# A change to a kernel

A Trainium2 kernel in raw Bass. Each change is traced through the code before it is run; then its result is given, and at the end why.

## The inputs

From the reference program:

~~~python
kernel_name = 'mk_adaln_d2_jaxref_r8_8c9f8e'
~~~

The reference program's inputs, by name, type and shape:

~~~text
L0_attn_x: float32 [8, 512, 128]
L0_attn_Wc_down: float32 [128, 64]
L0_attn_Wq_up: float32 [64, 128]
L0_attn_Wkv_up: float32 [64, 16]
L0_attn_Wc_proj: float32 [128, 128]
L0_ffn_Wr: float32 [128, 8]
L0_ffn_W1: float32 [8, 128, 512]
L0_ffn_b1: float32 [8, 512]
L0_ffn_W2: float32 [8, 512, 128]
L0_ffn_b2: float32 [8, 128]
L0_c: float32 [8, 128]
L0_wmod: float32 [128, 768]
L1_attn_W_qkv: float32 [128, 384]
L1_attn_ln_gamma: float32 [8]
L1_attn_ln_beta: float32 [8]
L1_attn_W_proj: float32 [128, 128]
L1_attn_b_proj: float32 [128]
L1_ffn_W_r: float32 [128, 128]
L1_ffn_W_k: float32 [128, 128]
L1_ffn_W_v: float32 [128, 128]
L1_ffn_mu_r: float32 [128]
L1_ffn_mu_k: float32 [128]
L1_c: float32 [8, 128]
L1_wmod: float32 [128, 768]
~~~

## The kernel

This version passes the check below. Parts that the changes do not touch are left out, as marked.

~~~python
from contextlib import ExitStack
import concourse.bass as bass
from concourse import mybir
F32 = mybir.dt.float32
BF16 = mybir.dt.bfloat16
I32 = mybir.dt.int32
ALU = mybir.AluOpType
ACT = mybir.ActivationFunctionType
AX_X = mybir.AxisListType.X
P = 128
NB, T, D = 8, 512, 128
NT = T // P
NTILE = NB * NT
NH, DH = 16, 8
LAT = 64
NE, DI = 8, 512
CAP = 1024
NC_DI = DI // P
NS = CAP // P
ROW = D + NE
EPS = 1e-5
BIG = 1.0e30
PARTS = 3
NPR = PARTS * PARTS * DH
KR = 96
KM = KR + PARTS
QB = 3
NSTEP = 10
STEPS = [(g, i) for g in range(NT) for i in range(g + 1)]
W1WIN = 64
# ... lines 31 to 48 stand in the diff
    for k, c in enumerate(cost):
        s, x = divmod(min(int(acc / sum(cost) * n), n - 1), SLOTS)
        if s < HEAD_STEPS:
            out[NSTEP - HEAD_STEPS + s, x].append((2, k))
        else:
            out[s - HEAD_STEPS, x].append((1, k))
        acc += c
    return out
PLACES = spread_groups()
CHUNKS = [[k for x in range(SLOTS) for k in PLACES[s, x]] for s in range(NSTEP)]
class Shared:
    pass
class Misc:
    def __init__(self, order, banks):
        self.banks = banks
        self.index = {u: k for k, u in enumerate(order)}
# ... lines 65 to 84 left out
    ctx = ExitStack()
    with ctx:
        program(nc, ctx, ins, out)
def program(nc, ctx, ins, out):
    def sb(name, shape, dt=F32):
        return ctx.enter_context(nc.sbuf_tensor(name, shape, dt))
    def sem(name):
        return ctx.enter_context(nc.semaphore(name))
    mid = ExitStack()
    a0 = ExitStack()
    def sbm(name, shape, dt=F32):
        return mid.enter_context(nc.sbuf_tensor(name, shape, dt))
    def sb0(name, shape, dt=F32):
        return a0.enter_context(nc.sbuf_tensor(name, shape, dt))
    def dram(name, shape, dt):
# ... lines 100 to 106 stand in the diff
    d_tab = dram("d_tab", [NB * T, ROW], F32)
    d_hT = dram("d_hT", [D, NB * T], F32)
    d_acc = dram("d_acc", [NB * T, D], F32)
    bank = [a0.enter_context(nc.psum_tensor(f"bank{i}", [P, 512], F32)) for i in range(4)]
    ps_s = [a0.enter_context(nc.psum_tensor(f"ps_s{i}", [P, 1024], F32)) for i in range(2)]
    ps_mx, ps_y, ps_misc = bank[0:2], bank[2], bank[3]
    X = sb("X", [P, NTILE, D])
    ident = sb("ident", [P, P])
    identb = sb("identb", [P, P], BF16)
    maskT = sb("maskT", [P, P], BF16)
    neghalf = sb("neghalf", [P, NT])
    onehot = sb("onehot", [NB, NB, P])
    modT = sb("modT", [P, 2, NCH, NB])
    modR = sb("modR", [NB, 2, NCH * D])
    zrow = sb("zrow", [P, D])
# ... lines 122 to 124 left out
    GG = sb("GG", [P, NB, D])
    WPG = sb("WPG", [P, NB, D])
    WVG = sb("WVG", [P, NB, D])
    BPG = sb("BPG", [P, NB, D])
    m1 = sb("m1", [P, 2])
    gmean = sb("gmean", [P, 2 * NH])
    w_qkv = sb("w_qkv", [P, 3 * D])
    w_proj = sb("w_proj", [P, D])
    b_proj = sb("b_proj", [P, D])
    w_cm = sb("w_cm", [P, 3, D])
    mu = sb("mu", [P, 2])
    gamma = sb("gamma", [P, 1])
    beta = sb("beta", [P, 1])
    SC = sbm("SC", [P, NE, NTILE])
    w1 = sbm("w1", [P, NE, DI])
# ... lines 140 to 145 stand in the diff
    wmod = sb0("wmod", [P, 2, NCH * D])
    gtmp = sb0("gtmp", [NB, 2, 2, D])
    w_down = sb0("w_down", [P, LAT])
    w_q = sb0("w_q", [LAT, D])
    w_kv = sb0("w_kv", [LAT, 2 * DH])
    w_cp = sb0("w_cp", [P, D])
    w_r = sb0("w_r", [P, NE])
    Q = [sb0(f"Q{i}", [P, NH, T], BF16) for i in range(QB)]
    K = [sb0(f"K{i}", [P, T], BF16) for i in range(QB)]
    VE = [sb0(f"VE{i}", [P, NT, 32]) for i in range(QB)]
    PR = [sb0(f"PR{i}", [P, 4, 512]) for i in range(2)]
    MX = [sb0(f"MX{i}", [P, 64]) for i in range(2)]
    stat = sb0("stat", [P, NT, 6])
    mv = [sb0(f"mv{i}", [P, NT, 2]) for i in range(2)]
    ve = sb0("ve", [P, NT])
# ... lines 161 to 165 left out
    qs = sb0("qs", [P, PARTS, T], BF16)
    qr = sb0("qr", [P, T])
    ks = sb0("ks", [P, PARTS, P], BF16)
    kr = sb0("kr", [P, P])
    ms = sb0("ms", [64, PARTS, P], BF16)
# ... lines 171 to 173 left out
    lc = sb0("lc", [P, NH * T // P])
    rc = sb0("rc", [P, NH * T // P])
    rl = sb0("rl", [P, T])
    yn = sb0("yn", [P, T])
    wg = sb0("wg", [P, D])
    cb = [sb0(f"cb{i}", [P, 3, D]) for i in range(2)]
    stat2 = sb0("stat2", [P, NT, 6])
    mv2 = sb0("mv2", [P, NT, 2])
    ve2 = sb0("ve2", [P, NT])
    rs2 = sb0("rs2", [P, NT])
    xn2 = sb0("xn2", [P, NT, D])
    tab = sb0("tab", [P, NT, ROW])
    h2T = sb0("h2T", [P, T])
    lgm = sb0("lgm", [P, NT])
    lge = sb0("lge", [P, NT, NE])
    lgx = sb0("lgx", [P, NT, NE])
    lgs = sb0("lgs", [P, NT])
    lgr = sb0("lgr", [P, NT])
# ... lines 192 to 197 stand in the diff
    s_downT, s_downT_cp, s_fold, s_fold_cp = (sem("w_down_transposed"), sem("w_down_copied"), sem("w_folded"),
                                              sem("w_fold_copied"))
    s_mod_e, s_silu, s_modps, s_modR = sem("mod_exp"), sem("silu_ready"), sem("mod_ps_full"), sem("mod_rows_done")
    names = ["sT_full", "exp_done", "pv_done", "mx_full", "red_done", "misc_full", "misc_free",
             "mv_rdy", "xn_rdy", "q1_rdy", "q2_rdy", "q3_rdy", "k1_rdy", "k2_rdy", "k3_rdy",
             "m_rdy", "y_ev", "rc_rdy", "yn_rdy", "wg_rdy", "mv2_rdy", "xn2_rdy", "h2_rdy", "lgx_rdy", "tab_rdy"]
    S = {n: sem("a0_" + n) for n in names}
    dnames = ["q_st0", "q_st1", "k_st0", "k_st1", "q_in0", "q_in1", "m_st", "m_in0", "m_in1", "y_st0", "y_st1",
              "yt_in", "lc_in", "r_st", "rl_in", "h_st", "tab_st", "cb_st", "cb_in0", "cb_in1"]
    DS = {n: sem("a0_" + n) for n in dnames}
    s_dve, s_pool = sem("dve_chain"), sem("pool_chain")
    tl_pe, tl_dve, tl_rs = sem("a0_last_pe"), sem("a0_last_dve"), sem("a0_last_rstd")
    tab7 = BPG[:, :, :].rearrange("p b d -> p (b d)")[:, 0:NT * ROW].rearrange("p (i f) -> p i f", f=ROW)
    SCh = WPG[:, 0:2, :].rearrange("p h (e x) -> p h e x", x=P // NE)
    hT7 = GG[:, 0:NT, :].rearrange("p i d -> p (i d)")
# ... lines 213 to 219 left out
    def per_head(name):
        return bass.AP(ins[name].tensor, 0, [[0, NH], [1, DH], [1, 1]])
    late_weights = [
        (w_qkv[:, :], ins["L1_attn_W_qkv"]), (w_proj[:, :], ins["L1_attn_W_proj"]),
        (b_proj[:, :], bass.AP(ins["L1_attn_b_proj"].tensor, 0, [[0, P], [1, D]])),
# ... lines 225 to 240 left out
    def bc(ap, shape):
        return ap.to_broadcast(shape)
    def tensor_part(pe):
        pe.wait_ge(s_wqkv, 16 * len(qkv_weights))
        pe.wait_ge(s_eye, 1)
# ... lines 246 to 267 left out
        def scores_T(b, s, half):
# ... lines 269 to 276 left out
            for hh in range(2):
                hg = 2 * half + hh
                last = nc.tensor.matmul(ps_s[half][:, 512 * hh:512 * hh + 512], K[b % QB][0:KM, P * i:P * i + P],
                                        Q[b % QB][0:KM, 4 * hg:4 * hg + 4, P * g:P * g + P],
                                        start=True, stop=(i < g), skip_group_check=(i == g))
            if i == g:
                for c in range(2):
                    part = ps_s[half][:, 512 * c:512 * c + 512].rearrange("p (h q) -> p h q", q=P)
                    eye = bc(identb[64 * c:64 * c + 64, 64 * c:64 * c + 64].unsqueeze(1), [64, 4, 64])
                    for turn in range(2):
                        o = 64 * (c ^ turn)
                        last = nc.tensor.matmul(part[:, :, o:o + 64], (maskT, maskX)[turn][64 * c:64 * c + 64, :], eye,
                                                start=False, stop=(turn == 1), tile_position=(64 * c, 0),
                                                skip_group_check=True)
            last.then_inc(S["sT_full"], 1)
        def values(t, part):
            b, s = divmod(t, NSTEP)
            g, i = STEPS[s]
            if part == 1:
                return
            pe.wait_ge(S["exp_done"], 2 * t + 2)
            if s == 0:
                pe.wait_ge(S["misc_free"], M0.full(("v", b)))
            if i == 0 and NT * b + g >= 1:
                pe.wait_ge(S["y_ev"], NT * b + g)
            for j in range(4):
                last = nc.tensor.matmul(ps_y[32 * j:32 * j + 32, :], VE[b % QB][:, i, :], PR[t % 2][:, j, :],
                                        start=(i == 0), stop=(i == g), tile_position=(0, 32 * j))
            last.then_inc(S["pv_done"], 1)
        def maxima(n, groups):
            for o, k in groups:
# ... lines 308 to 326 stand in the diff
            if kind == "hT":
                pe.wait_ge(S["xn_rdy"], b + 1)
                for i in range(NT):
                    last = nc.tensor.transpose(m[:, P * i:P * i + P], xn[:, i, :], ident[:, :])
            elif kind == "q":
                last = nc.tensor.matmul(m[:, :], w_fold[:, 0:D], hT[:, :], start=True, stop=True)
            elif kind == "k":
                pe.wait_ge(S["misc_free"], M0.full(("hT", b)))
                if b == 0:
                    pe.wait_ge(s_fold_cp, 1)
                for i in range(NT):
                    last = nc.tensor.matmul(m[32 * i:32 * i + DH, 0:P], w_fold[:, D:D + DH], hT[:, P * i:P * i + P],
                                            start=True, stop=True, tile_position=(0, 32 * i))
            elif kind == "v":
                for i in range(NT):
                    last = nc.tensor.matmul(m[:, DH * i:DH * i + DH], hT[:, P * i:P * i + P],
                                            w_fold[:, D + DH:D + 2 * DH], start=True, stop=True)
            elif kind == "m":
                pe.wait_ge(S["red_done"], NGRP * (b + 1))
                last = nc.tensor.transpose(m[0:64, 0:P], MX[b % 2][:, :], ident[:, :])
# ... lines 347 to 395 left out
        for n in range(-LEAD, NB + TAIL):
            for s in range(NSTEP):
# ... lines 398 to 413 left out
                if n == LB and s in (2, 4, 7):
                    last_rows_T((2, 4, 7).index(s), ps_mx[0])
                if n == LB and s == 8:
                    last_outputs_T(0, ps_mx[1], 3)
                if n == LB and s == 9:
                    last_project(0, ps_mx[0], 4)
                if n == NB and s == 0:
                    last_rows_T(3, ps_misc)
                    last_h_T(0, ps_mx[1], 6)
                    last_outputs_T(1, ps_misc, 7)
                    last_logits(0, ps_mx[0], 8)
# ... lines 425 to 428 left out
    def scalar_part(act):
# ... lines 430 to 437 left out
        def misc(kind, b):
# ... lines 439 to 445 left out
            elif kind == "q":
                full((kind, b))
                if b >= 1:
                    act.wait_ge(DS[f"q_st{(b - 1) % 2}"], 16 * PARTS * ((b - 1) // 2 + 1))
# ... lines 450 to 494 left out
    def vector_part(dve):
        def lk(ins):
            link(dve, s_dve, ins)
        nc.vector.memset(neghalf[:, :], -0.5)
        nc.vector.memset(zrow[:, :], 0.0)
        for v in VE:
            nc.vector.memset(v[:, :, :], 0.0)
        lk(nc.vector.memset(K[0][:, :].bitcast(F32), 0.0))
        for v in VE:
            nc.vector.memset(v[:, :, DH:DH + 1], 1.0)
        lk(nc.vector.memset(K[0][KR:KM, :], -1.0))
        dve.wait_ge(s_mod_e, 1)
        lk(nc.vector.tensor_scalar_add(sT_e[:, :, :], sT_e[:, :, :], 1.0))
        lk(nc.vector.reciprocal(siluT[:, :, :], sT_e[:, :, :]))
        nc.vector.tensor_tensor(siluT[:, :, :], siluT[:, :, :], cT[:, :, :], ALU.mult).then_inc(s_silu, 1)
        def modulation_columns():
# ... lines 511 to 516 stand in the diff
            for k in K[1:]:
                lk(nc.vector.memset(k[KR:KM, :], -1.0))
        def modulation_rows():
            dve.wait_ge(s_modps, 2)
            lk(nc.vector.tensor_copy(modT[:, 1, :, :].rearrange("p c b -> p (c b)"), ps_y[:, 2 * NB:(2 + NCH) * NB]))
            for c in (1, 4):
                lk(nc.vector.tensor_scalar_add(modT[:, 1, c, :], modT[:, 1, c, :], 1.0))
            for l in range(2):
                lk(nc.vector.tensor_copy(modR[:, l, :].rearrange("b (h f) -> b h f", h=2),
                                         ps_s[l][0:NB, :].rearrange("b (h f) -> b h f", h=2)[:, :, 0:384]))
            gates = modR[:, :, :].rearrange("b l (h r) -> b l h r", h=2)[:, :, :, 2 * D:3 * D]
            for l in range(2):
                lk(nc.vector.tensor_scalar(gtmp[:, l, :, :], gates[:, l, :, :], 0.0, 2.0, ALU.is_ge, ALU.mult))
                lk(nc.vector.scalar_tensor_tensor(gates[:, l, :, :], gtmp[:, l, :, :], -1.0, gates[:, l, :, :],
                                                  ALU.add, ALU.mult))
                lk(nc.vector.tensor_scalar(gates[:, l, :, :], gates[:, l, :, :], 0.25, None, ALU.max))
# ... lines 533 to 546 left out
        def misc(kind, b):
# ... lines 548 to 550 left out
                if b >= 1:
                    dve.wait_ge(S["q3_rdy"], b)
                nc.vector.tensor_tensor(qr[:, :], m[:, :], qs[:, 0, :], ALU.subtract).then_inc(S["misc_free"], 1)
                free((kind, b))
                nc.vector.tensor_copy(qs[:, 1, :], qr[:, :]).then_inc(S["q2_rdy"], 1)
            elif kind == "k":
                dve.wait_ge(S["k1_rdy"], b + 1)
                if b >= 1:
                    dve.wait_ge(S["k3_rdy"], b)
                nc.vector.tensor_tensor(kr[:, :], m[:, 0:P], ks[:, 0, :], ALU.subtract).then_inc(S["misc_free"], 1)
                free((kind, b))
                nc.vector.tensor_copy(ks[:, 1, :], kr[:, :]).then_inc(S["k2_rdy"], 1)
            elif kind == "v":
                full((kind, b))
                nc.vector.tensor_copy(VE[b % QB][:, :, 0:DH],
                                      m[:, 0:NT * DH].rearrange("p (i d) -> p i d", d=DH)).then_inc(S["misc_free"], 1)
# ... lines 567 to 573 stand in the diff
                lk(nc.vector.tensor_copy(ms[:, 1, :], mr[:, :]))
                nc.vector.tensor_tensor(ms[:, 2, :], mr[:, :], ms[:, 1, :], ALU.subtract).then_inc(S["m_rdy"], 1)
            elif kind == "pj":
                full((kind, b))
                nc.vector.tensor_tensor(X[:, NT * b:NT * b + NT, :], X[:, NT * b:NT * b + NT, :],
                                        m[:, :].rearrange("p (i d) -> p i d", i=NT), ALU.add).then_inc(S["misc_free"], 1)
            elif kind == "lg":
                full((kind, b))
                lg = m[:, 0:NT * NE].rearrange("p (i e) -> p i e", i=NT)
                lk(nc.vector.tensor_reduce(lgm[:, :], lg, AX_X, ALU.max))
                if b >= 1:
                    dve.wait_ge(S["lgx_rdy"], b)
                nc.vector.tensor_tensor(lge[:, :, :], lg, bc(lgm[:, :].unsqueeze(2), [P, NT, NE]),
                                        ALU.subtract).then_inc(S["misc_free"], 1)
            elif kind == "h2" and b >= LB - 2:
                full((kind, b))
                dve.wait_ge(DS["h_st"], 16 * b)
                nc.vector.tensor_copy(h2T[:, :], m[:, :]).then_inc(S["misc_free"], 1)
        def gates(b, lo, hi, out_):
# ... lines 593 to 597 left out
            lk(nc.vector.tensor_tensor(out_[:, lo:hi, D:ROW], lgx[:, lo:hi, :],
                                       bc(lgr[:, lo:hi].unsqueeze(2), [P, hi - lo, NE]), ALU.mult))
# ... lines 600 to 613 left out
        def last_rows(g, bank_, done):
# ... lines 615 to 618 left out
            nc.vector.tensor_tensor(yrows[:, g, :].rearrange("p (j l d) -> p l j d", j=4, l=4), v4[:, :, :, 0:DH],
                                    bc(r4.unsqueeze(3), [P, 4, 4, DH]), ALU.mult).then_inc(tl_dve, 1)
# ... lines 621 to 639 left out
            shifted(LB, *TILES[k], tab7).then_inc(tl_dve, 1)
        def last_logits(k, bank_, done):
            lo, hi = TILES[k]
            dve.wait_ge(tl_pe, done)
            lg = bank_[:, NE * lo:NE * hi].rearrange("p (i e) -> p i e", e=NE)
            lk(nc.vector.tensor_reduce(lgm[:, lo:hi], lg, AX_X, ALU.max))
            if k == 0:
                dve.wait_ge(S["lgx_rdy"], LB)
            nc.vector.tensor_tensor(lge[:, lo:hi, :], lg, bc(lgm[:, lo:hi].unsqueeze(2), [P, hi - lo, NE]),
                                    ALU.subtract).then_inc(tl_dve, 1)
        def last_gates(k):
            lo, hi = TILES[k]
            gates(LB, lo, hi, tab7).then_inc(tl_dve, 1)
        for n in range(-LEAD, NB + TAIL):
            for s in range(NSTEP):
# ... lines 655 to 669 stand in the diff
                    dve.wait_ge(s_x[min(b, 2)], 16 if b < 2 else 16 * (NB - 2))
                    norm_stats(X[:, NT * b:NT * b + NT, :], stat, mv[b % 2], S["mv_rdy"])
                    if b == 0:
                        modulation_columns()
                b = n - 2
                if 0 <= b < LB - 1 and s == 0:
                    dve.wait_ge(S["misc_free"], M0.full(("pj", b)))
                    if b >= 1:
                        dve.wait_ge(S["xn2_rdy"], b)
                    norm_stats(X[:, NT * b:NT * b + NT, :], stat2, mv2, S["mv2_rdy"])
                b = n - 1
                if 0 <= b < LB and s == 1:
                    dve.wait_ge(DS[f"cb_in{b % 2}"], 16 * (b // 2 + 1))
                    nc.vector.tensor_tensor(wg[:, :], cb[b % 2][:, 0, :], w_cp[:, :], ALU.mult).then_inc(S["wg_rdy"], 1)
                if 0 <= b < LB and s == 3:
# ... lines 685 to 690 left out
                if n == LB and s in (2, 4, 7):
                    last_rows((2, 4, 7).index(s), ps_mx[0], (2, 4, 7).index(s) + 1)
# ... lines 693 to 708 left out
                if n == LB and s == 8:
                    last_copy(hT, ps_mx[1], 0, 4)
                if n == LB and s == 9:
                    dve.wait_ge(S["h2_rdy"], LB)
                    last_add(0, ps_mx[0], 5)
                if n == NB and s == 0:
                    gates(LB - 1, 0, NT, tab).then_inc(S["tab_rdy"], 1)
                    last_h(0)
                    last_rows(3, ps_misc, 6)
                    dve.wait_ge(S["misc_full"], M0.full(("lg", LB - 1)))
                    last_copy(hT7, ps_mx[1], 0, 7)
                    last_copy(hT, ps_misc, 1, 8)
                    last_logits(0, ps_mx[0], 9)
                    last_add(1, ps_misc, 10)
                    last_gates(0)
                    last_h(1)
                    last_copy(hT7, ps_misc, 1, 11)
# ... lines 726 to 731 stand in the diff
                if 0 <= b < LB - 2 and s == 9:
                    gates(b, 0, NT, tab).then_inc(S["tab_rdy"], 1)
        barrier(dve, 1)
    def gpsimd_part(pool):
        def lk(ins):
            link(pool, s_pool, ins)
        lk(nc.gpsimd.memset(ident[:, :], 0.0))
        lk(nc.gpsimd.affine_select(out=ident[:, :], in_=ident[:, :], compare_op=ALU.not_equal, fill=1.0, base=0,
                                   pattern=[[-1, P]], channel_multiplier=1))
        lk(nc.gpsimd.memset(identb[:, :], 0.0))
        lk(nc.gpsimd.affine_select(out=identb[:, :], in_=identb[:, :], compare_op=ALU.not_equal, fill=1.0, base=0,
                                   pattern=[[-1, P]], channel_multiplier=1))
        lk(nc.gpsimd.memset(maskT[:, :], 0.0))
        lk(nc.gpsimd.affine_select(out=maskT[:, :], in_=maskT[:, :], compare_op=ALU.is_ge, fill=-BIG, base=0,
                                   pattern=[[-1, P]], channel_multiplier=1))
# ... lines 747 to 750 left out
        nc.gpsimd.drain().then_inc(s_eye, 1)
# ... lines 752 to 778 left out
        for n in range(-LEAD, NB + TAIL):
            for s in range(NSTEP):
                b = n + 2
                if 0 <= b < NB and s == 0:
                    pool.wait_ge(S["mv_rdy"], b + 1)
                    lk(nc.gpsimd.tensor_scalar(ve[:, :], mv[b % 2][:, :, 1], EPS, None, ALU.add))
                    lk(nc.gpsimd.tensor_tensor(rs[b % 2][:, :], ve[:, :], neghalf[:, :], ALU.pow))
                    if b >= 1:
                        pool.wait_ge(S["misc_full"], M0.full(("hT", b - 1)))
                    norm_apply(xn, X[:, NT * b:NT * b + NT, :], mv[b % 2], rs[b % 2], S["xn_rdy"])
                    if b == 0:
                        lk(nc.gpsimd.memset(onehot[:, :, :], 0.0))
                        lk(nc.gpsimd.affine_select(out=onehot[:, :, :], in_=onehot[:, :, :], compare_op=ALU.not_equal, fill=1.0,
                                                   base=0, pattern=[[-1, NB], [0, P]], channel_multiplier=1))
                        clear(Q[0])
                if 0 <= b < NB and s == 3:
                    pool.wait_ge(S["k2_rdy"], b + 1)
                    nc.gpsimd.tensor_tensor(ks[:, 2, :], kr[:, :], ks[:, 1, :], ALU.subtract).then_inc(S["k3_rdy"], 1)
                if 0 <= b < NB and s == 4:
                    pool.wait_ge(S["q2_rdy"], b + 1)
                    nc.gpsimd.tensor_tensor(qs[:, 2, :], qr[:, :], qs[:, 1, :], ALU.subtract).then_inc(S["q3_rdy"], 1)
                    if b == 0:
                        for q in Q[1:]:
                            clear(q).then_inc(s_qz, 1)
                b = n - 2
                if 0 <= b < LB - 1 and s == 0:
                    pool.wait_ge(S["mv2_rdy"], b + 1)
                    lk(nc.gpsimd.tensor_scalar(ve2[:, :], mv2[:, :, 1], EPS, None, ALU.add))
                    lk(nc.gpsimd.tensor_tensor(rs2[:, :], ve2[:, :], neghalf[:, :], ALU.pow))
                    if b >= 1:
                        pool.wait_ge(S["h2_rdy"], b)
                    norm_apply(xn2, X[:, NT * b:NT * b + NT, :], mv2, rs2, S["xn2_rdy"])
                if 0 <= b < LB - 1 and s == 3:
                    pool.wait_ge(S["xn2_rdy"], b + 1)
                    pool.wait_ge(DS[f"cb_in{b % 2}"], 16 * (b // 2 + 1))
                    if b >= 1:
                        pool.wait_ge(DS["tab_st"], 16 * b)
                        pool.wait_ge(S["misc_full"], M0.full(("h2", b - 1)))
                    h = tab[:, :, 0:D]
                    lk(nc.gpsimd.tensor_tensor(h, xn2[:, :, :], bc(cb[b % 2][:, 2:3, :], [P, NT, D]), ALU.mult))
                    nc.gpsimd.tensor_tensor(h, h, bc(cb[b % 2][:, 1:2, :], [P, NT, D]),
# ... lines 820 to 838 left out
    def sync_part(sp):
# ... lines 840 to 859 left out
        for n in range(-LEAD, NB + TAIL):
            for s in range(NSTEP):
# ... lines 862 to 868 left out
                if 0 <= b < LB and s == 0:
                    for par in range(2):
                        sp.wait_ge(DS[f"y_st{par}"], 64 * 2 * (b + 1))
# ... lines 872 to 875 left out
                    sp.dma_start(lc[:, :], bass.AP(y.tensor, DH * T, [[(DH + 1) * T, NH], [64, T // 64], [1, 64]])
                                 ).then_inc(DS["lc_in"], 16)
                    sp.dma_start(yt[:, :], bass.AP(y.tensor, 0, [[(DH + 1) * T, NH], [T, DH], [1, T]])
                                 ).then_inc(DS["yt_in"], 16)
                if 0 <= b < LB and s == 4:
# ... lines 881 to 886 left out
                    sp.dma_start(rl[:, :], bass.AP(r.tensor, 0, [[T, NH], [0, DH], [1, T]])).then_inc(DS["rl_in"], 16)
# ... lines 888 to 890 left out
                if 0 <= n < NB and s == 5:
# ... lines 892 to 895 left out
                    sp.dma_start(cb[n % 2][:, :, :].rearrange("p a d -> p (a d)"),
                                 bass.AP(d_cb.tensor, 3 * D * n, [[0, P], [1, 3 * D]])).then_inc(DS[f"cb_in{n % 2}"], 16)
                b = n + 2
                if 0 <= b < NB and s == 4:
                    par = b % 2
                    sp.wait_ge(S["k3_rdy"], b + 1)
                    if b >= 2:
                        sp.wait_ge(DS[f"q_in{par}"], 96 * (b // 2))
                    for i in range(NT):
                        sp.dma_start(bass.AP(d_k[par].tensor, P * i, [[T, DH], [DH * T, PARTS], [1, P]]),
                                     ks[32 * i:32 * i + DH, :, :]).then_inc(DS[f"k_st{par}"], 16)
                if 0 <= b < NB and s == 5:
                    par = b % 2
                    sp.wait_ge(DS[f"k_st{par}"], 64 * (b // 2 + 1))
                    for c in range(PARTS):
                        sp.dma_start(K[b % QB][24 * c:24 * c + 24, :],
                                     bass.AP(d_k[par].tensor, c * DH * T, [[0, PARTS], [T, DH], [1, T]])
                                     ).then_inc(DS[f"q_in{par}"], 16)
                    if b == 1:
                        sp.wait_ge(s_qz, QB - 1)
                    sp.wait_ge(S["q3_rdy"], b + 1)
                    for a in range(PARTS):
                        sp.dma_start(bass.AP(d_q[par].tensor, a * D * T, [[T, NH], [NH * T, DH], [1, T]]),
                                     qs[:, a, :]).then_inc(DS[f"q_st{par}"], 16)
                    sp.wait_ge(DS[f"q_st{par}"], 48 * (b // 2 + 1))
                    for c in range(PARTS):
                        sp.dma_start(Q[b % QB][24 * c:24 * c + 24].rearrange("r h q -> r (h q)"),
                                     bass.AP(d_q[par].tensor, 0, [[NH * T, PARTS * DH], [1, NH * T]])
                                     ).then_inc(DS[f"q_in{par}"], 16)
                b = n + 1
                if 0 <= b < NB and s == 7:
                    par = b % 2
# ... lines 928 to 938 stand in the diff
                    sp.wait_ge(S["misc_free"], M0.full(("h2", b)))
                    sp.dma_start(d_hT[:, T * b:T * b + T], h2T[:, :]).then_inc(DS["h_st"], 16)
                if 0 <= n < NB and s == 9:
                    for dst, src in late_weights[n::NB]:
                        sp.dma_start(dst, src, allow_slow_non_contiguous=True).then_inc(s_lw, 16)
                    if n == 0:
                        sp.dma_start(d_acc.rearrange("(i p) d -> p i d", p=P),
                                     bc(zrow[:, :].unsqueeze(1), [P, NTILE, D])).then_inc(s_lw, 16)
                b = n - 2
                if 0 <= b < LB and s == 9:
                    sp.wait_ge(S["tab_rdy"], b + 1)
                    sp.dma_start(d_tab[T * b:T * b + T, :].rearrange("(i p) f -> p i f", p=P),
                                 tab[:, :, :]).then_inc(DS["tab_st"], 16)
        sp.wait_ge(tl_dve, 14)
        sp.dma_start(d_hT[:, T * LB:T * NB], hT7).then_inc(DS["h_st"], 16)
# ... lines 954 to 963 left out
    g.identb = identb
# ... lines 965 to 979 left out
    g.computed = sem("experts_computed")
# ... lines 981 to 1013 left out
def moe(nc, ctx, g):
# ... lines 1015 to 1017 left out
    def sem(name):
        return ctx.enter_context(nc.semaphore(name))
    def bc(ap, shape):
        return ap.to_broadcast(shape)
# ... lines 1022 to 1024 left out
    CHUNK_OF = {it: c for c, it in enumerate(it for it, e in enumerate(ITS) if e == 0)}
# ... lines 1026 to 1084 left out
    consts, r_ps, r_sel = sem("r_consts"), sem("r_products"), sem("r_selections")
    rnd, cnt_rdy, sum_rdy = sem("r_round_chain"), sem("r_counts"), sem("r_sums")
    b2_in = sem("m_b2_loaded")
    SCORES_T, THRESHOLDS, ABOVE, EQUAL, IOTAS, RANKS = range(1, 7)
    THR_ROWS, IS_ABOVE, IS_EQUAL, NEEDED, SELECTED = range(1, 6)
    R_rdy, l_ps, l_free, idx_rdy = sem("m_onehot"), sem("m_list_ps"), sem("m_list_copied"), sem("m_idx")
    gat = [[sem(f"m_gathered{i}_{h}") for h in range(2)] for i in range(4)]
    scat = sem("m_scattered")
    x_ps, x_cp, h_ps, h_cp, o_ps, o_cp, oT_ps, y_rdy = (sem("m_" + n) for n in
# ... lines 1094 to 1096 left out
    d_in = [sem(f"m_rows_loaded{c}") for c in range(4)]
    gb_ps, gb_cp, b2g_rdy = sem("m_gate_column_ps"), sem("m_gate_column"), sem("m_b2_gated")
    wT_ps, wT_cp, gg_ps, gg_cp = sem("p_wT_ps"), sem("p_wT"), sem("p_gates_ps"), sem("p_gates")
# ... lines 1100 to 1103 left out
    def gpsimd_part(pool):
# ... lines 1105 to 1108 left out
        nc.gpsimd.tensor_tensor(b2g[:, :], gbT[:, :], bc(b2T[:, 0:1], [P, NB]), ALU.mult).then_inc(b2g_rdy, 1)
        pool.wait_ge(g.tab_st, 16 * NB)
        def gathers(rx):
# ... lines 1112 to 1115 left out
            for k in range(NS):
                nc.gpsimd.indirect_dma_start(out=XG[rx % 4][:, k, :], out_offset=None, in_=g.d_tab,
                                             in_offset=bass.IndirectOffsetOnAxis(ap=idx[:, rx + 1, k:k + 1], axis=0)
                                             ).then_inc(gat[rx % 4][k // 4], 16)
        def scatters(rx):
            if rx >= 1:
                pool.wait_ge(scat, 16 * NS * rx)
            for k in range(NS):
                if k % 4 == 0:
                    pool.wait_ge(y_rdy, 2 * rx + k // 4 + 1)
                nc.gpsimd.indirect_dma_start(out=g.d_acc, out_offset=bass.IndirectOffsetOnAxis(ap=idx[:, rx + 1, k:k + 1], axis=0),
# ... lines 1127 to 1138 left out
    def vector_part(dve):
# ... lines 1140 to 1151 left out
        with dve.Fori(0, DIGITS // UNROLL) as q:
            for x in range(UNROLL):
# ... lines 1154 to 1159 left out
                V.tensor_tensor(nxt[:, :], bc(thr[:, 0:1], [P, 3]),
                                biti[:, bass.ds(r + 1, 1), :].rearrange("p o k -> p (o k)"), ALU.bitwise_or)
# ... lines 1162 to 1165 left out
                V.tensor_tensor(take[:, :], takef[:, :], bitf[:, bass.ds(r, 1)], ALU.mult).then_inc(rnd, 1)
                dve.wait_ge(rnd, 4 * r + 3)
                V.tensor_tensor(cand[:, :], nxt[:, :], bc(take[:, 0:1], [P, 3]), ALU.bitwise_or).then_inc(rnd, 1)
# ... lines 1169 to 1171 left out
        V.tensor_copy(thb[:, :], bc(thr[:, :].bitcast(F32), [P, P])).then_inc(r_sel, 1)
# ... lines 1173 to 1175 left out
        V.tensor_tensor(gt[:, :, :], g.SC[:, :, :], bc(TH[:, :].unsqueeze(2), full3), ALU.is_gt).then_inc(r_sel, 1)
        V.tensor_tensor(eq[:, :, :], g.SC[:, :, :], bc(TH[:, :].unsqueeze(2), full3), ALU.is_equal).then_inc(r_sel, 1)
# ... lines 1178 to 1187 left out
        lk(V.tensor_tensor(sel[:, :, :], pos[:, :, :], bc(need[:, :].unsqueeze(2), full3), ALU.is_lt))
# ... lines 1189 to 1199 left out
        def tile_onehot(e):
            wide = [P, NTILE, NS]
            lk(V.tensor_tensor(ohA[:, :, :], bc(stile[:, e, :].unsqueeze(2), wide), bc(kval[:, :].unsqueeze(1), wide),
                               ALU.is_equal))
            V.tensor_tensor(A[:, e, :, 0:NS], ohA[:, :, :], bc(iota[:, 0:NTILE].unsqueeze(2), wide), ALU.mult)
            lk(V.tensor_scalar(A[:, e, :, NS:2 * NS], ohA[:, :, :], iota_p[:, 0:1], None, ALU.mult))
        def onehot(rx):
# ... lines 1207 to 1209 left out
            V.tensor_tensor(R[rx % 2][:, :, :], bc(ps_r[:, 0:P].unsqueeze(1), [P, NTILE, P]),
                            bc(slotf[:, rx + 1, :].unsqueeze(2), [P, NTILE, P]), ALU.is_equal).then_inc(R_rdy, 1)
# ... lines 1212 to 1224 left out
        V.scalar_tensor_tensor(qk4, bc(g.gmean[:, :].unsqueeze(2), [P, 2 * NH, DH]), -1.0 / DH, qk4, ALU.mult, ALU.add)
# ... lines 1226 to 1234 left out
        for it in range(LOOP, len(ITS)):
            e, j = ITS[it], it - LOOP
            rx = e - 1
            if e:
# ... lines 1239 to 1241 left out
                for h in range(2):
# ... lines 1243 to 1246 left out
                    V.tensor_tensor(Y[rx % 2][:, 4 * h:4 * h + 4, :], ps_o[h][:, :].rearrange("p (k d) -> p k d", d=D),
                                    bc(XG[rx % 4][:, 4 * h:4 * h + 4, D + e:D + e + 1], [P, 4, D]),
# ... lines 1249 to 1262 left out
    def tensor_part(pe):
# ... lines 1264 to 1334 left out
        def gates(b):
# ... lines 1336 to 1338 left out
            for k, (l, c) in enumerate(((0, 5), (1, 2), (1, 5))):
# ... lines 1340 to 1377 left out
        for it in range(LOOP, len(ITS)):
# ... lines 1379 to 1433 left out
        for it in range(len(ITS)):
# ... lines 1435 to 1463 left out
HU = NH // 2
# ... lines 1465 to 1512 left out
def block1(nc, ctx, g, out):
# ... lines 1514 to 1516 left out
    def sem(name):
        return ctx.enter_context(nc.semaphore(name))
    def bc(ap, shape):
        return ap.to_broadcast(shape)
# ... lines 1521 to 1529 left out
    head = sb("head", [P, NH])
# ... lines 1531 to 1541 left out
    var = [sb(f"var{i}", [P, NT, 2 * NH]) for i in range(2)]
    nwt = sb("nwt", [P, NT, 2 * NH])
    half = sb("half", [P, NT, 2 * NH], I32)
    rq = [sb(f"rq{i}", [P, NT, 2 * NH]) for i in range(2)]
# ... lines 1546 to 1550 left out
    rcp = sb("rcp", [P, 2, NH])
# ... lines 1552 to 1570 left out
    S = {n: sem("b1_" + n) for n in names}
    k_in = [sem(f"b1_keys_in{i}") for i in range(2)]
    first_keys, head_rdy = sem("b1_first_keys"), sem("b1_head_mask")
    acc_in, o_st = [sem(f"b1_acc_in{i}") for i in range(2)], sem("b1_out_stored")
# ... lines 1575 to 1580 left out
    def keys_loaded(b):
        return 16 * NH * (b // 2 + b % 2)
# ... lines 1583 to 1614 left out
    def first_rows(dve):
# ... lines 1616 to 1619 left out
        lk(V.tensor_tensor(AC[0][:, :, :], AC[0][:, :, :], bc(GG[:, 0:1, :], [P, NT, D]), ALU.mult))
        lk(V.tensor_tensor(rows(0), rows(0), AC[0][:, :, :], ALU.add))
        norm_stats(lk, rows(0), stat, mv[0], S["mv"])
    def first_root(pool):
        G = nc.gpsimd
        pool.wait_ge(S["mv"], 1)
        link(pool, s_pool, G.tensor_scalar(ve[0][:, :], mv[0][:, :, 1], EPS, None, ALU.add))
        G.tensor_tensor(rs[0][:, :], ve[0][:, :], g.neghalf[:, :], ALU.pow).then_inc(S["rs"], 1)
# ... lines 1628 to 1634 left out
    def tensor_part(pe):
        T_ = nc.tensor
        def misc(kind, b):
# ... lines 1638 to 1647 left out
            elif kind[:2] == "qk":
# ... lines 1649 to 1651 left out
                for w in range(2):
                    for h2 in range(2):
                        last = T_.matmul(m[64 * h2:64 * h2 + 64, 2 * D + 64 * w:2 * D + 64 * w + 64],
                                         hT[:, P * i + 64 * w:P * i + 64 * w + 64],
                                         g.w_qkv[:, 2 * D:3 * D].rearrange("c (a b d) -> c b a d", b=2, d=DH)[:, h2],
                                         start=True, stop=True, tile_position=(0, 64 * h2), skip_group_check=True)
# ... lines 1658 to 1662 left out
            elif kind[0] == "n":
                tile = NT * b + int(kind[1])
                pe.wait_ge(S["yrow"], tile + 1)
                for hh in range(2):
                    last = T_.transpose(m[:, P * hh:P * hh + P], yrow[tile % 2][:, P * hh:P * hh + P], ident[:, :])
# ... lines 1668 to 1704 left out
        def scores(U):
# ... lines 1706 to 1715 left out
            for j in range(4):
                q = P * i + 32 * j
                o = P * i + 64 * (j // 2)
                for hh in range(2):
                    last = T_.matmul(ps_s[(U + hh) % SB][32 * j:32 * j + 32, :], QT[b % 2][64 * hh:64 * hh + 64, q:q + 32],
                                     KB[b % 2][64 * hh:64 * hh + 64, :, o:o + 64], start=True, stop=True,
                                     tile_position=(64 * hh, 32 * j))
# ... lines 1723 to 1731 left out
        def values(U):
            b, u = divmod(U, NU)
            i, hh = divmod(u, 2)
            tile = U // 2
            pe.wait_ge(S["pt"], U + 1)
            if hh == 0 and tile >= 1:
                pe.wait_ge(S["yrow"], tile)
            for w in range(2):
                for k in range(HU // 2):
                    c = ((i * HU + k + HU // 2 * hh) * 2 + w) * 2 * DV
                    last = T_.matmul(ps_v[32 * k:32 * k + 32, P * hh + 64 * w:P * hh + 64 * w + 64], VF[b % 3][:, c:c + 32],
                                     PT[U % 2][:, P * k + 64 * w:P * k + 64 * w + 64], start=True, stop=True,
                                     tile_position=(0, 32 * k), skip_group_check=True)
# ... lines 1745 to 1754 left out
    def scalar_part(act):
        A_ = nc.scalar
        A_.activation(KB[1][:, :, :].rearrange("p h (a d) -> p (h a) d", d=D), bc(g.zrow[:, :].unsqueeze(1), [P, HU * T // D, D]),
# ... lines 1758 to 1852 left out
    def vector_part(dve):
# ... lines 1854 to 1873 left out
        def normalise_rows(tile):
# ... lines 1875 to 1881 left out
            V.tensor_tensor(YN[:, i, :].rearrange("p (a b d) -> p a b d", b=2, d=DH), v4[:, :, :, 0:DH],
                            bc(rcp[:, tile % 2, :].rearrange("p (a b) -> p a b", b=2).unsqueeze(3), [P, HU, 2, DH]),
# ... lines 1884 to 1897 left out
        for U in SLOTS1:
            if 0 <= U < NU * NB:
# ... lines 1900 to 1904 left out
                V.tensor_tensor(SU[U % 3][:, :].rearrange("p (h s) -> p h s", h=HU), s3,
                                bc(mxs[U % 2][:, :].unsqueeze(2), [P, HU, 512 // HU]),
# ... lines 1907 to 1984 left out
            for b in at1("qkn", U):
# ... lines 1986 to 1990 left out
                V.tensor_tensor(QKN[:, :, :].rearrange("p i (h d) -> p (i h) d", d=DH),
                                QK[b % 2][:, :, :].rearrange("p i (h d) -> p (i h) d", d=DH),
                                bc(rq[b % 2][:, :, :].rearrange("p i h -> p (i h)").unsqueeze(2),
                                   [P, NT * 2 * NH, DH]), ALU.mult).then_inc(S["qkn"], 1)
    def gpsimd_part(pool):
        G = nc.gpsimd
        def lk(ins):
            link(pool, s_pool, ins)
        def norm_apply(dst, src, m_, r_, rdy):
            for i in range(NT):
                last = G.tensor_scalar(dst[:, i, :], src[:, i, :], m_[:, i, 0:1], r_[:, i:i + 1],
                                       ALU.subtract, ALU.mult)
            last.then_inc(rdy, 1)
        def rstd(ve_, m_, dst):
            lk(G.tensor_scalar(ve_[:, :], m_[:, :, 1], EPS, None, ALU.add))
            lk(G.tensor_tensor(dst[:, :], ve_[:, :], g.neghalf[:, :], ALU.pow))
        def add_acc(b):
            a = AC[b % 2]
            pool.wait_ge(acc_in[b % 2], 16 * (b // 2 + 1))
            lk(G.tensor_tensor(a[:, :, :], a[:, :, :], bc(GG[:, b:b + 1, :], [P, NT, D]), ALU.mult))
            G.tensor_tensor(rows(b), rows(b), a[:, :, :], ALU.add).then_inc(S["xadd"], 1)
        add_acc(1)
        lk(G.memset(head[:, :], 1.0))
        lk(G.affine_select(out=head[:, :], in_=head[:, :], compare_op=ALU.is_ge, fill=0.0, base=0,
                           pattern=[[-DH, NH]], channel_multiplier=1))
        lk(G.affine_select(out=head[:, :], in_=head[:, :], compare_op=ALU.is_ge, fill=0.0, base=DH - 1,
                           pattern=[[DH, NH]], channel_multiplier=-1))
        G.tensor_tensor(pair[:, :], head[:, 0:HU], head[:, HU:NH], ALU.add).then_inc(head_rdy, 1)
        pool.wait_ge(S["mv"], 2)
        lk(G.tensor_scalar(ve[1][:, :], mv[1][:, :, 1], EPS, None, ALU.add))
        G.tensor_tensor(rs[1][:, :], ve[1][:, :], g.neghalf[:, :], ALU.pow).then_inc(S["rs"], 1)
        for U in SLOTS1:
# ... lines 2023 to 2025 left out
            for b in [b for b, x in late1("xo", U) if not x]:
                evacuated(pool, ("kv", b))
                G.tensor_tensor(rows(b), rows(b), OU[:, :, :], ALU.add).then_inc(S["xo"], 1)
            for b in at1("bias", U):
                pool.wait_ge(S["xn"], b + 1)
                G.tensor_tensor(rows(b), rows(b), bc(BPG[:, b:b + 1, :], [P, NT, D]), ALU.add).then_inc(S["bp"], 1)
# ... lines 2032 to 2037 left out
            for b in at1("newton", U):
                if b >= 1:
                    pool.wait_ge(S["rq0"], b + 1)
                    newton(G, lk, b)
            for b, x in late1("ka2", U):
# ... lines 2043 to 2046 left out
                G.tensor_tensor(KA2[:, c0:c1], KA[:, c0:c1], KA[:, c0:c1], ALU.mult).then_inc(S["ka2"], 1)
            for b, x in late1("xn2", U):
                pool.wait_ge(S["mv2"], turn(b, x))
                if mixed_late(b):
# ... lines 2051 to 2053 left out
                    lk(G.tensor_scalar(ve2[:, lo:hi], mv2[:, lo:hi, 1], EPS, None, ALU.add))
                    G.tensor_tensor(rs2[:, lo:hi], ve2[:, lo:hi], g.neghalf[:, lo:hi], ALU.pow).then_inc(S["rs2"], 1)
# ... lines 2056 to 2060 left out
    def sync_part(sp):
        ov = out.rearrange("b (i p) d -> b p i d", p=P)
        for U in SLOTS1:
# ... lines 2064 to 2067 left out
            for b in at1("kT", U):
                if b >= 1:
# ... lines 2070 to 2074 left out
                    for h in range(NH):
# ... lines 2076 to 2102 left out
~~~

## The check

Each version is built for the chip and then run in the instruction-level simulator with its race detector on. The run must end, and the outputs must be finite and agree with the reference within bounds. A version can fail by a data race, a semaphore race, a deadlock, NaN or inf, wrong values, a read of memory that it has not written, or a refusal by the build. The simulator fills memory that was never written with NaN and refuses most reads of bytes that still belong to an earlier tile.

## Change 1, to the kernel above

~~~diff
--- before.py
+++ after.py
@@ -31,18 +31,21 @@
 DIGITS = 15
 UNROLL = 5
 NCH = 6
+QW = 32
+NQB = T // QW
+NHG = NH * QW // P
 def max_groups():
     out = []
-    for g in range(NT):
-        per = 512 // (P * (g + 1))
-        out += [(g, list(range(h, h + per))) for h in range(0, NH, per)]
+    for j in range(NQB):
+        per = min(512 // (QW * (j + 1)), NHG)
+        out += [(j, list(range(c, min(c + per, NHG)))) for c in range(0, NHG, per)]
     return out
 GROUPS = max_groups()
 NGRP = len(GROUPS)
 HEAD_STEPS, BODY_STEPS = 1, 8
 SLOTS = 4
 def spread_groups():
-    cost = [P * (g + 1) * len(hs) + 500 for g, hs in GROUPS]
+    cost = [QW * (j + 1) * len(cs) + 500 for j, cs in GROUPS]
     out = {(s, x): [] for s in range(NSTEP) for x in range(SLOTS)}
     n = (HEAD_STEPS + BODY_STEPS) * SLOTS
     acc = 0
@@ -100,7 +103,7 @@
         return nc.dram_tensor(name, shape, dt, kind="Internal").ap()
     d_q = [dram(f"d_q{i}", [PARTS, DH, NH, T], BF16) for i in range(2)]
     d_k = [dram(f"d_k{i}", [PARTS, DH, T], BF16) for i in range(2)]
-    d_m = [dram(f"d_m{i}", [PARTS, 64, P], BF16) for i in range(2)]
+    d_m = [dram(f"d_m{i}", [PARTS, NH, T], BF16) for i in range(2)]
     d_y = [dram(f"d_y{i}", [NH, DH + 1, T], F32) for i in range(2)]
     d_r = [dram(f"d_r{i}", [NH, T], F32) for i in range(2)]
     d_cb = dram("d_cb", [NB, 3 * D], F32)
@@ -140,6 +143,7 @@
     w2 = sbm("w2", [P, NE, NC_DI, D])
     b1T = sbm("b1T", [P, NE, NC_DI])
     maskX = sb0("maskX", [P, P], BF16)
+    maskQ = sb0("maskQ", [P, QW], BF16)
     cT = sb0("cT", [P, 2, NB])
     sT_e = sb0("sT_e", [P, 2, NB])
     siluT = sb0("siluT", [P, 2, NB])
@@ -192,6 +196,7 @@
     s_x = [sem("x_loaded0"), sem("x_loaded1"), sem("x_loaded_rest")]
     s_w, s_wqkv, s_wrest = sem("weights_loaded"), sem("qkv_weights_loaded"), sem("other_weights_loaded")
     s_eye, s_modT = sem("masks_ready"), sem("mod_columns_done")
+    s_mq = sem("block_mask_ready")
     s_qz = sem("queries_cleared")
     s_lw = sem("late_weights_loaded")
     s_phase = sem("phase_done")
@@ -308,19 +313,29 @@
                 b = n + o
                 if not 0 <= b < NB:
                     continue
-                g, hs = GROUPS[k]
+                j, cs = GROUPS[k]
                 G = NGRP * b + k
-                w = P * (g + 1)
+                w = QW * (j + 1)
                 if k == 0:
                     pe.wait_ge(DS[f"q_in{b % 2}"], 96 * (b // 2 + 1))
+                if G == 0:
+                    pe.wait_ge(s_mq, 1)
                 if G >= 2:
                     pe.wait_ge(S["red_done"], G - 1)
-                for x, h in enumerate(hs):
-                    nc.tensor.matmul(ps_mx[G % 2][:, x * w:(x + 1) * w], Q[b % QB][0:KR, h, P * g:P * g + P],
-                                     K[b % QB][0:KR, 0:w], start=(x == 0), stop=False, skip_group_check=True)
-                diag = ps_mx[G % 2][:, 0:len(hs) * w].rearrange("p (x w) -> p x w", w=w)[:, :, w - P:w]
-                nc.tensor.matmul(diag, identb[:, :], bc(maskT[:, :].unsqueeze(1), [P, len(hs), P]),
-                                 start=False, stop=True, skip_group_check=True).then_inc(S["mx_full"], 1)
+                for x, c in enumerate(cs):
+                    for hh in range(4):
+                        o = QW * hh
+                        nc.tensor.matmul(ps_mx[G % 2][o:o + QW, x * w:(x + 1) * w],
+                                         Q[b % QB][0:KR, 4 * c + hh, QW * j:QW * j + QW],
+                                         K[b % QB][0:KR, 0:w], start=(x == 0), stop=False, tile_position=(0, o),
+                                         skip_group_check=True)
+                diag = ps_mx[G % 2][:, 0:len(cs) * w].rearrange("p (x w) -> p x w", w=w)[:, :, w - QW:w]
+                for hh in range(4):
+                    o = QW * hh
+                    last = nc.tensor.matmul(diag[o:o + QW], identb[:, o:o + QW],
+                                            bc(maskQ[:, :].unsqueeze(1), [P, len(cs), QW]), start=False, stop=True,
+                                            tile_position=(0, o), skip_group_check=True)
+                last.then_inc(S["mx_full"], 1)
         def misc(kind, b):
             acquire((kind, b))
             m = ps_misc
@@ -511,6 +526,11 @@
             dve.wait_ge(s_modps, 1)
             lk(nc.vector.tensor_copy(modT[:, 0, 0:2, :].rearrange("p c b -> p (c b)"), ps_y[:, 0:2 * NB]))
             nc.vector.tensor_scalar_add(modT[:, 0, 1, :], modT[:, 0, 1, :], 1.0).then_inc(s_modT, 1)
+        def block_mask():
+            dve.wait_ge(s_eye, 1)
+            for o in range(0, P, QW):
+                last = nc.vector.tensor_copy(maskQ[o:o + QW, :], maskT[o:o + QW, o:o + QW])
+            last.then_inc(s_mq, 1)
         def other_keys():
             for k in K[1:]:
                 lk(nc.vector.memset(k[:, :].bitcast(F32), 0.0))
@@ -567,7 +587,7 @@
             elif kind == "m":
                 full((kind, b))
                 if b >= 1:
-                    dve.wait_ge(DS["m_st"], 16 * b)
+                    dve.wait_ge(DS["m_st"], 16 * PARTS * b)
                 lk(nc.vector.tensor_copy(ms[:, 0, :], m[0:64, 0:P]))
                 nc.vector.tensor_tensor(mr[:, :], m[0:64, 0:P], ms[:, 0, :], ALU.subtract).then_inc(S["misc_free"], 1)
                 free((kind, b))
@@ -655,15 +675,15 @@
                 for o, k in CHUNKS[s]:
                     b = n + o
                     if 0 <= b < NB:
-                        g, hs = GROUPS[k]
+                        j, cs = GROUPS[k]
                         G = NGRP * b + k
-                        w = P * (g + 1)
+                        w = QW * (j + 1)
                         dve.wait_ge(S["mx_full"], G + 1)
                         if k == 0 and b >= 2:
                             dve.wait_ge(S["misc_full"], M0.full(("m", b - 2)))
-                        c = NH * g + hs[0]
-                        nc.vector.tensor_reduce(MX[b % 2][:, c:c + len(hs)],
-                                                ps_mx[G % 2][:, 0:len(hs) * w].rearrange("p (x w) -> p x w", w=w),
+                        c = NHG * j + cs[0]
+                        nc.vector.tensor_reduce(MX[b % 2][:, c:c + len(cs)],
+                                                ps_mx[G % 2][:, 0:len(cs) * w].rearrange("p (x w) -> p x w", w=w),
                                                 AX_X, ALU.max).then_inc(S["red_done"], 1)
                 b = n + 2
                 if 0 <= b < NB and s == 0:
@@ -726,6 +746,7 @@
                     last_logits(1, ps_misc, 12)
                     last_gates(1)
                 if n == -2 and s == 5:
+                    block_mask()
                     other_keys()
                     modulation_rows()
                 b = n - 2
@@ -928,11 +949,12 @@
                     sp.wait_ge(S["m_rdy"], b + 1)
                     if b >= 2:
                         sp.wait_ge(DS[f"m_in{par}"], 48 * (b // 2))
-                    sp.dma_start(d_m[par].rearrange("a g f -> g a f"), ms[:, :, :]).then_inc(DS["m_st"], 16)
-                    sp.wait_ge(DS["m_st"], 16 * (b + 1))
                     for a in range(PARTS):
-                        sp.dma_start(Q[b % QB][KR + a:KR + a + 1, :, :],
-                                     bass.AP(d_m[par].tensor, a * 64 * P, [[P, NH], [NH * P, NT], [1, P]])
+                        sp.dma_start(bass.AP(d_m[par].tensor, a * NH * T, [[QW, NQB], [4 * T, NHG], [T, 4], [1, QW]]),
+                                     ms[:, a, :]).then_inc(DS["m_st"], 16)
+                    sp.wait_ge(DS["m_st"], 16 * PARTS * (b + 1))
+                    for a in range(PARTS):
+                        sp.dma_start(Q[b % QB][KR + a:KR + a + 1, :, :], d_m[par][a:a + 1, :, :]
                                      ).then_inc(DS[f"m_in{par}"], 16)
                 if (s == 7 and 0 <= n - 2 < LB - 2) or (n, s) in ((LB, 4), (NB, 0)):
                     b = n - 2
~~~

### Trace

1. The hunks, in order.
- Constants: QW = 32, NQB = 16, NHG = 4. Groups become (query block j, head groups cs), so PLACES and CHUNKS change.
- `d_m`: [3, 64, 128] becomes [3, 16, 512], the same size.
- New `maskQ` [128, 32] bf16 and new semaphore `s_mq`.
- PE `maxima`: column-tiled matmuls into `ps_mx[G % 2]`, four mask matmuls, a wait on `s_mq`.
- DVE `block_mask` writes `maskQ` from `maskT`.
- DVE "m": the wait on `m_st` becomes `16 * PARTS * b`.
- DVE reduce: column `NHG * j + cs[0]` of `MX`.
- `block_mask()` is called at n = -2, s = 5.
- SP: three stores to `d_m`, and new loads into Q rows 96 to 98.

2. Groups. per = min(16 // (j+1), 4).
- j = 0..3: per 4, one group each, giving 4.
- j = 4: per 3, groups [0,1,2] and [3], giving 2.
- j = 5..7: per 2, giving 6.
- j = 8..15: per 1, giving 32.

NGRP = 44. The old count was 4 + 8 + 16 + 16 = 44, so the totals of `mx_full` and `red_done` are unchanged. Widths are 4·128 = 512 at j = 3, 480 at j = 4, 512 at j = 7 and 512 at j = 15, all inside one bank. MX columns 4j + c run from 0 to 63 with none repeated.

3. Placement. Cost sum: the width part is 32·4·136 = 17408, plus 22000, total 39408 over n = 36 slots, so 1094.7 per slot.
- acc before k: 0, 628, 1384, 2268, 3280, 4260, 4920.
- Slots: 0, 0, 1, 2, 2, 3, 4.

Groups 0 to 5 land in step 9 with offset 2. The old costs began 1012 per group against 42480/36 = 1180 per slot: acc 4048 is slot 3 and 5060 is slot 4, so groups 0 to 4 stood there. The last group has acc = 39408 − 1012 = 38396, slot 35, s = 8, placed at step 7 with offset 1. The old last group had 41468/1180 = 35.1, also slot 35. First and last positions match, and order in k is monotone on both engines. `red_done >= G - 1` means reduces 0..G−2 are done, which frees bank G % 2. The PE step loop is partly left out.

4. Can the `s_mq` wait deadlock? G = 0 is issued on PE at n = -2, s = 9. `block_mask` runs on DVE at n = -2, s = 5 and waits only on `s_eye`, raised by `nc.gpsimd.drain().then_inc(s_eye, 1)` before Pool's loop. The first DVE wait on `mx_full` comes at s = 9, after it. No cycle forms. `s_mq` has one increment and one wait.

5. Is `maskQ` fully written before PE reads it? Four copies write partitions 0, 32, 64 and 96, 32 each, all 32 columns, so coverage is complete. Only `last` increments. The Trainium skill, PSUM page, states that the VectorE queue is strict FIFO and that an update attached to an engine instruction fires on its completion. The four destinations are disjoint and no copy reads another's output. Each copy has one SBUF input on the same quadrant as its output. `maskT` is written before the drain, and `dve.wait_ge(s_eye, 1)` orders the read. Later groups follow G = 0 in PE order. The neighbour `other_keys` touches K[1:] only.

6. Mask values. `maskT` keeps 0 where p − i ≥ 0 and holds −BIG elsewhere. So maskQ[32·hh + r, i] is 0 for i ≤ r. The mask matmul has lhsT `identb[:, o:o + QW]` [128, 32], so out[r, x, i] = maskQ[o + r, i]. Row r is query 32j + r and diagonal column i is key 32j + i, so keys after the query are masked. Other rows contribute 0·(−1e30) = 0, which is finite. Keys beyond w are all later than the block.

7. Accumulation flags. The Trainium skill, PSUM page, says a first matmul clears the written-bits of the whole bank on only the quadrants it writes, and that groups in different quadrants are independent. Take j = 4, cs = [0,1,2]. For x = 0, each hh starts quadrant hh and writes columns 0:160. For x = 1 and 2, `start=False` meets cleared bits in columns 160:480 and overwrites. The mask matmuls then add onto columns 128:160, 288:320 and 448:480, whose bits are set. The page warns about different row tiles writing one bank, but every new matmul has row position 0 in `tile_position=(0, o)`, with o equal to the output's start partition. Matmuls end in program order on TensorE, so the increment on `last` covers the group. The reduce reads 0:len(cs)·w on all 128 partitions, every element written.

8. Layout of the maxima. MX[32·hh + r, 4j + c] is the maximum for head 4c + hh, query 32j + r. After the transpose, `ms` has partition 4j + c and free index 32·hh + r. The store's destination is `[[32, 16], [2048, 4], [512, 4], [1, 32]]`, giving offset 32j + 512(4c + hh) + r, which is d_m[a, head, query]. The element order j, c, hh, r matches the source. The count is 16·4·4·32 = 8192 = 64·128. The largest offset is 480 + 6144 + 1536 + 31 = 8191, and each element is named once. The load copies [1, 16, 512] onto `Q[...][KR + a:KR + a + 1, :, :]`, identical shapes.

9. Is the store's pattern legal? The c and hh dimensions merge, since 2048 = 4·512, into [512, 16], so the destination has three real dimensions with contiguous runs of 32 bf16. The source takes partitions from dim 0 and one contiguous run of 128. Both sides are bf16, so SP needs no cast. Matching the two sides means 64 partitions against 16 × 4 and 128 against 4 × 32. The Trainium skill does not say how the builder splits such shapes, so a refusal here is possible but is not shown by the printed lines.

10. `m_st` counts. Each batch now adds 48. SP waits for 48, 96, … 384 for b = 0 … 7. Can batch b+1's increments fill batch b's wait? SP issues batch b+1's stores only after passing `sp.wait_ge(DS["m_st"], 16 * PARTS * (b + 1))`, so each target is the full total issued. DVE's wait of 48b before rewriting `ms` is likewise exact, because batch b's stores need `m_rdy >= b + 1`, which DVE raises after that wait. `m_in` still receives three increments, matching `48 * (b // 2)`, and this wait protects `d_m[par]` from being overwritten while it is read.

11. Group 5 now runs one step earlier. Its inputs are covered by the `q_in` wait at k = 0, and MX reuse by the `misc_full` wait at k = 0. It reads Q rows 0:96 only, apart from rows 96 to 98. In the tail, n = LB has b = n + 1 = NB out of range, so the shared use of `ps_mx` there meets no new group.

12. Space. `maskQ` adds 64 bytes per partition; the total cannot be formed from the printed lines.

13. No fault was found in counts, flags, coverage or layout. The riskiest new access is the PE read of `maskQ`, closed by `pe.wait_ge(s_mq, 1)`. The remaining risk is a build refusal of the strided store to `d_m`. The version should pass.

Verdict before the run: it passes the check (chance of passing: 77 in 100).

### Result

The version passed the check. It also gave the right result on a Trainium2 chip.

## Why change 1 passed

A near version failed with a data race:

~~~text
RaceCondition: Serialization hazard (Pool instruction with Q7 core 2 reading SBUF partitions 32-47 then Pool instruction with Q7 core 0 reading SBUF partitions 32-47): the earlier instruction is Pool instruction #26 and engine Pool is only synchronized with Pool instructions through #23 when the current instruction issues; two Q7 cores both reading, or both writing, the same 16 SBUF partitions at the same time can corrupt data and hang the Pool engine (seen on trn2 hardware). Make the Pool engine wait for the earlier instruction's completion before it issues the current one.
Earlier instruction:
[cut]
~~~

From that version to this one:

~~~diff
--- before.py
+++ after.py
@@ -527,4 +527,9 @@
             lk(nc.vector.tensor_copy(modT[:, 0, 0:2, :].rearrange("p c b -> p (c b)"), ps_y[:, 0:2 * NB]))
             nc.vector.tensor_scalar_add(modT[:, 0, 1, :], modT[:, 0, 1, :], 1.0).then_inc(s_modT, 1)
+        def block_mask():
+            dve.wait_ge(s_eye, 1)
+            for o in range(0, P, QW):
+                last = nc.vector.tensor_copy(maskQ[o:o + QW, :], maskT[o:o + QW, o:o + QW])
+            last.then_inc(s_mq, 1)
         def other_keys():
             for k in K[1:]:
@@ -742,4 +747,5 @@
                     last_gates(1)
                 if n == -2 and s == 5:
+                    block_mask()
                     other_keys()
                     modulation_rows()
@@ -814,7 +820,4 @@
                     nc.gpsimd.tensor_tensor(qs[:, 2, :], qr[:, :], qs[:, 1, :], ALU.subtract).then_inc(S["q3_rdy"], 1)
                     if b == 0:
-                        for o in range(0, P, QW):
-                            last = nc.gpsimd.tensor_copy(maskQ[o:o + QW, :], maskT[o:o + QW, o:o + QW])
-                        last.then_inc(s_mq, 1)
                         for q in Q[1:]:
                             clear(q).then_inc(s_qz, 1)
~~~

The delicate new piece is how `maskQ` is built: four 32-partition copies `maskT[o:o + QW, o:o + QW]` for o = 0, 32, 64, 96, issued back to back, with only `last` incrementing `s_mq`.

The near version issued these through `nc.gpsimd.tensor_copy`. In a Pool compute instruction the Q7 cores are counted from the operand's start partition, so the copy at o = 32 reads partitions 32-47 with core 0, as the message says of its later instruction. The earlier instruction read the same partitions with core 2, which means an operand starting at partition 0 and reaching at least partition 47. It is likely the preceding `qs[:, 2, :]` subtraction, which increments `q3_rdy` but is not waited on by Pool; the message is cut before naming it.

The deciding rule comes from the message: two Q7 cores reading the same 16 partitions at once can corrupt data and hang Pool. The Trainium skill, GPSIMD Engine Reference, adds that consecutive Pool instructions are no barrier between cores.

This version keeps that subtraction but moves the copies to `nc.vector.tensor_copy` in `block_mask`, so these offset Pool reads no longer follow it. `dve.wait_ge(s_eye, 1)` orders the read of `maskT`, and `pe.wait_ge(s_mq, 1)` orders the mask matmuls. A Pool version with a wait before the copies: not run.

The trace in hindsight. Step 5 decided it: the copies run on VectorE with disjoint destinations, between the `s_eye` and `s_mq` waits. The trace did not name the engine choice itself as the safeguard. The build and the chip run settle step 9's doubt about the strided `d_m` store and step 12's unformed space total. Steps 3 and 11 rested partly on left-out lines of the PE step loop, step 11 also on the value of `LB`, which is not printed; step 5 relied on the `s_eye` drain standing after left-out lines of Pool's setup.

To carry over. When a change adds GpSimd compute instructions whose operands start at a partition other than 0, count the Q7 cores from that start and check whether an earlier, unwaited Pool instruction reads or writes the same 16 partitions with a different core.
